# A change to a kernel

A Trainium2 kernel in raw Bass. Each change is traced through the code before it is run; then its result is given, and at the end why.

## The inputs

The reference program's inputs, by name, type and shape:

~~~text
L0_attn_a_x: float32 [8, 512, 128]
L0_attn_a_Wq: float32 [128, 128]
L0_attn_a_bq: float32 [128]
L0_attn_a_Wk: float32 [128, 128]
L0_attn_a_bk: float32 [128]
L0_attn_a_Wv: float32 [128, 128]
L0_attn_a_bv: float32 [128]
L0_attn_a_Wo: float32 [128, 128]
L0_attn_a_bo: float32 [128]
L0_attn_a_rel_emb: float32 [32, 16]
L0_attn_b_Wq: float32 [128, 128]
L0_attn_b_bq: float32 [128]
L0_attn_b_Wk: float32 [128, 128]
L0_attn_b_bk: float32 [128]
L0_attn_b_Wv: float32 [128, 128]
L0_attn_b_bv: float32 [128]
L0_attn_b_Wp: float32 [128, 128]
L0_attn_b_bp: float32 [128]
L0_ffn_gate_w: float32 [128, 8]
L0_ffn_gate_b: float32 [8]
L0_ffn_w1: float32 [8, 128, 512]
L0_ffn_b1: float32 [8, 512]
L0_ffn_w2: float32 [8, 512, 128]
L0_ffn_b2: float32 [8, 128]
L0_ffn_ws1: float32 [128, 512]
L0_ffn_bs1: float32 [512]
L0_ffn_ws2: float32 [512, 128]
L0_ffn_bs2: float32 [128]
~~~

## The kernel

This version passes the check below. Parts that the changes do not touch are left out, as marked.

~~~python
from contextlib import ExitStack
import concourse.bass as bass
from concourse import mybir
F32 = mybir.dt.float32
F32R = mybir.dt.float32r
BF16 = mybir.dt.bfloat16
F16 = mybir.dt.float16
ALU = mybir.AluOpType
ACT = mybir.ActivationFunctionType
AX = mybir.AxisListType
P = 128
NB, SEQ, D = 8, 512, 128
KB = SEQ // P
NBLK = NB * KB
H, HD = 16, 8
HH = H // 2
NGRP = H // 4
E, NE, HID = 8, 9, 512
HC = HID // P
BUCKETS, MAX_DIST = 32, 128
NV = 3 * P
EPS = 1e-5
MASK = -1e30
SCALE = float(HD) ** -0.5
QRUNS = [(0, 0, 3), (1, 0, 2), (2, 0, 1)]
KRUNS = [(0, 1, 3), (0, 1, 2), (0, 0, 1)]
# ... lines 27 to 33 stand in the diff
PFREE = {0: -2, 1: -1, 2: 0, 7: 1, 11: 2, 14: 3}
SPLITS = 3
ROUTED = (2 * NB * SEQ + E * (SEQ - 1)) // SEQ
SLOTB = ROUTED * KB
TILES = ROUTED + NB
MID = NB * SEQ // 2
PW = SEQ + (SEQ - P) + P + (SEQ - 2 * P)
PCOL = {0: (0, 0), 1: (SEQ, P), 3: (2 * SEQ - P, 3 * P), 2: (2 * SEQ, 2 * P)}
ROWBANKS = [[(3, 0, 512)], [(2, 0, 384), (0, 384, 128)], [(1, 0, 256)]]
COLBANKS = [[(0, 0, 512)], [(1, 0, 384), (3, 384, 128)], [(2, 0, 256)]]
def settle(eng, passed):
    eng.sem_inc(passed, 1)
class Core:
    def __init__(self, nc, ctx, prefix, clear=False):
        self.nc, self.ctx, self.prefix, self.sems = nc, ctx, prefix, [] if clear else None
        if clear:
            ctx.callback(self.clear)
# ... lines 51 to 53 left out
    def sb(self, name, shape, dt=F32):
        return self.ctx.enter_context(self.nc.sbuf_tensor(f"{self.prefix}_{name}", shape, dt))
    def bank(self, name, dt=F32):
        return self.ctx.enter_context(self.nc.psum_tensor(f"{self.prefix}_{name}_ps", [P, 2048 // (4 if dt == F32 else 2)], dt))
    def sem(self, name):
        if self.sems is None:
            return self.ctx.enter_context(self.nc.semaphore(f"{self.prefix}_{name}"))
        self.sems.append(self.nc.alloc_semaphore(f"{self.prefix}_{name}"))
        return self.sems[-1]
def load_constants(nc, ctx, x, resid, ident, identb, half_power, loaded):
    c = Core(nc, ctx, "init")
    zeroed, made = c.sem("zeroed"), c.sem("made")
    block = ctx.enter_context(nc.Block())
    rows = x.rearrange("b (k p) d -> p (b k) d", p=P)
    @block.sync
    def _(sp):
        for sem, blocks in zip(loaded, (slice(0, KB), slice(KB, NBLK))):
            sp.dma_start(resid[:, blocks, :], rows[:, blocks, :]).then_inc(sem, 16)
    @block.gpsimd
    def _(pool):
        nc.gpsimd.memset(half_power[:], -0.5)
        nc.gpsimd.memset(ident[:], 0.0).then_inc(zeroed, 1)
        nc.gpsimd.memset(identb[:], 0.0).then_inc(zeroed, 1)
        pool.wait_ge(zeroed, 2)
        for m in (ident, identb):
            nc.gpsimd.affine_select(out=m[:], in_=m[:], compare_op=ALU.not_equal, fill=1.0, base=0,
# ... lines 80 to 97 stand in the diff
        sp.dma_start(self.hot, self.onehot.rearrange("t b n -> b t n")).then_inc(self.s["rel_loaded"], 16)
# ... lines 99 to 121 stand in the diff
            self.nc.tensor.matmul(bank[0:H, 0:NV], self.rel, self.hot[:, t, :], start=True,
                                  stop=True).then_inc(self.s["vec_full"], 1)
    def make_vectors(self, dve):
        nc, vec, parts, done = self.nc, self.vec, self.parts, [0]
        def link(ins):
            done[0] += 1
            ins.then_inc(self.s["vec_chain"], 1)
            dve.wait_ge(self.s["vec_chain"], done[0])
        dve.wait_ge(self.s["vec_full"], 2)
        link(nc.vector.tensor_copy(self.far, self.up[0:H, NV - 1:NV]))
        for t, bank in enumerate((self.up, self.down)):
            ins = nc.vector.tensor_scalar(vec[:, t, :], bank[0:H, 0:NV], self.far[:, 0:1], SCALE, ALU.subtract, ALU.mult)
# ... lines 134 to 163 stand in the diff
        nc = self.nc
        nc.gpsimd.memset(self.keymask[:], 0.0).then_inc(self.zeroed, 1)
        nc.gpsimd.memset(self.rowmask[:], 0.0).then_inc(self.zeroed, 1)
        pool.wait_ge(self.zeroed, 2)
        nc.gpsimd.affine_select(out=self.keymask[:], in_=self.keymask[:], compare_op=ALU.is_ge, fill=MASK, base=0,
                                pattern=[[1, P]], channel_multiplier=-1).then_inc(self.made, 1)
        nc.gpsimd.affine_select(out=self.rowmask[:, 3 * P:], in_=self.rowmask[:, 3 * P:], compare_op=ALU.is_ge,
                                fill=MASK, base=0, pattern=[[-1, P]], channel_multiplier=1).then_inc(self.made, 1)
# ... lines 172 to 179 stand in the diff
              wsplit=None, pending=None):
    with ExitStack() as ctx:
        c = Core(nc, ctx, name, clear=relative is not None)
        scale = 1.0 if relative else SCALE
        qs = [c.sb(f"qs{i}", [P, H, SEQ], BF16) for i in range(2)]
        ks = [c.sb(f"ks{i}", [P, H, SEQ], BF16) for i in range(2)]
        wt = {n: c.sb(n, [P, D]) for n in ("wq", "wk", "wv", "wo")}
        bias_q, bias_k = c.sb("bias_q", [P, 1]), c.sb("bias_k", [P, 1])
        bias_qs = c.sb("bias_qs", [P, 1])
        bias_v, bias_o = c.sb("bias_v", [P, D]), c.sb("bias_o", [P, D])
# ... lines 190 to 194 left out
        xnT = [c.sb(f"xnT{i}", [P, SEQ]) for i in range(2)]
        xh, xl = c.sb("xh", [P, SEQ], F32R), c.sb("xl", [P, SEQ], F32R)
        wh, wl = ({n: c.sb(n + m, [P, D], F32R) for n in ("wq", "wk")} for m in "hl")
        qk32 = [c.sb(f"qk32_{i}", [P, SEQ]) for i in range(2)]
        rest = [c.sb(f"rest{i}", [P, SEQ]) for i in range(2)]
        qkp = [c.sb(f"qkp{i}", [P, 3, SEQ], BF16) for i in range(2)]
        vaug = [c.sb(f"vaug{i}", [P, KB, H, 32]) for i in range(2)]
        rowmax = c.sb("rowmax", [P, H, KB])
        max_rest = c.sb("max_rest", [P, 2, KB, HH])
        mparts = c.sb("mparts", [P, KB, 3, HH], BF16)
        mT = c.sb("mT", [3 * HH, SEQ], BF16)
        prob = [c.sb(f"prob{i}", [P, PW]) for i in range(NPB)]
        osb = [c.sb(f"osb{i}", [P, SEQ]) for i in range(2)]
        rsum = c.sb("rsum", [P, KB * 4])
        ctxn = c.sb("ctxn", [P, KB, H, HD])
        ctxT = c.sb("ctxT", [P, SEQ])
        if whole is not None:
            pair = c.sb("pair", [P, 2, HID])
        if pending is not None:
            yrows, slotu, share = pending
            yg = c.sb("yg", [P, NB, 2, KB, D])
        row_ps = [c.bank(f"row{i}") for i in range(3)]
# ... lines 217 to 223 stand in the diff
        names += [f"yg{b}_full" for b in range(NB)] if pending is not None else []
        s = {n: c.sem(n) for n in names}
        block = ctx.enter_context(nc.Block())
        SLOTS = [(1, "turn_ctx", 3, "old"), (2, "turn_out", 0, "old"), (3, "project", 0, "old"), (4, "turn_x", 0, "new2"),
                 (5, "turn_max", 1, "cur"), (6, "q", 0, "new2"), (7, "k", 0, "new2"), (8, "turn_ctx", 0, "cur"),
                 (9, "turn_ctx", 1, "cur"), (10, "v", 0, "new"), (11, "turn_max", 0, "new"), (13, "turn_ctx", 2, "cur")]
        def valid(b, which):
            n = {"old": b - 1, "cur": b, "new": b + 1, "new2": b + 2}[which]
            return 0 <= n < NB
# ... lines 233 to 249 left out
        def work_uses(kind_b, base, slot):
            for n, u in enumerate(uses[kind_b]):
                if u[0] == slot:
                    yield u, base + n
        def earlier(like, base, what, arg):
            before = uses[like - 1]
            at = [n for n, u in enumerate(before) if u[1:3] == (what, arg)][0]
            return base - len(before) + at
        def number_of(like, base, what, arg):
            return base + [n for n, u in enumerate(uses[like]) if u[1:3] == (what, arg)][0]
        def batch_of(b, which):
            return b + {"old": -1, "cur": 0, "new": 1, "new2": 2}[which]
        @block.sync
        def _(sp):
            tables.load(sp)
            for n in ("wq", "wk", "wv", "wo"):
                sp.dma_start(wt[n][:], w[n]).then_inc(s["w_loaded"], 16)
            sp.dma_start(bias_q[:], w["bq"].unsqueeze(1)).then_inc(s["w_loaded"], 16)
            sp.dma_start(bias_k[:], w["bk"].unsqueeze(1)).then_inc(s["w_loaded"], 16)
            sp.dma_start(bias_v[:], w["bv"].partition_broadcast(P)).then_inc(s["w_loaded"], 16)
            sp.dma_start(bias_o[:], w["bo"].partition_broadcast(P)).then_inc(s["w_loaded"], 16)
            def load_half(m, par, half):
                heads = slice(HH * half, HH * (half + 1))
                for which, (dst, runs) in enumerate(((qs[par], QRUNS), (ks[par], KRUNS))):
                    sp.wait_ge(s[f"{'qk'[which]}_written"], (m + 1) * 48)
                    t = 0
                    for first, stride, count in runs:
                        of = scratch[par, which, first:first + (count if stride else 1), :, heads, :]
                        if not stride:
                            of = of.broadcast_to([count, HD, HH, SEQ])
                        of = of.rearrange("t d h n -> t d (h n)")
                        sp.dma_start(dst[HD * t:HD * (t + count), heads, :], of).then_inc(s[f"half{half}_loaded{par}"], 16)
                        t += count
            def clear_max(par, half):
                sp.dma_start(qs[par][MROW:MROW + 3, HH * half:HH * (half + 1), :], zeros).then_inc(s[f"half{half}_loaded{par}"], 16)
            def load_max(number, par, half, stored):
                sp.wait_ge(s["m_stored"], stored)
                sp.dma_start(qs[par][MROW:MROW + 3, HH * half:HH * (half + 1), :],
                             maxima[half].rearrange("(a h) q -> a h q", a=3)).then_inc(s["m_loaded"], 16)
# ... lines 289 to 298 left out
            def step(b, like, base):
                par = like % 2
                if 0 <= like < NB:
                    load_max(number_of(like, base, "turn_max", 1), par, 1, b * 32 + 32)
                next_weights(b * SPLITS, like, 0)
                if 0 <= like + 2 < NB:
                    m = b + 2
                    for part in range(3):
                        for which in range(2):
                            sp.wait_ge(s[f"part_{'qk'[which]}"], m * 3 + part + 1)
                            sp.dma_start(scratch[par, which, part].rearrange("d h n -> h d n"),
                                         qkp[which][:, part]).then_inc(s[f"{'qk'[which]}_written"], 16)
# ... lines 311 to 316 stand in the diff
                    if like >= 0:
                        sp.wait_ge(s["col_full"], b * (3 * H) + 3 * HH)
                    clear_max(par, 0)
                    load_half(m, par, 0)
                    if like == -2:
                        tables.store(sp)
                        tables.spread_rows(sp)
                if 0 <= like < NB - 1:
                    load_max(number_of(like, base, "turn_max", 0), 1 - par, 0, b * 32 + 48)
                next_weights(b * SPLITS + 1, like, 1)
                if 0 <= like + 2 < NB:
                    if like >= 0:
                        sp.wait_ge(s["col_full"], b * (3 * H) + 3 * H)
# ... lines 330 to 334 left out
                if like == -2:
                    tables.spread_keys(sp)
# ... lines 337 to 343 left out
        def _(pool):
            def step(b, like, base):
# ... lines 346 to 349 left out
                if 0 <= like + 2 < NB:
                    m = b + 2
                    pool.wait_ge(s["ln_mv"], m + 1)
                    settle(pool, passed["pool"])
                    nc.gpsimd.tensor_scalar(var_eps[:], meanvar[:, :, 1], EPS, None, ALU.add).then_inc(s["ln_eps"], 1)
                    pool.wait_ge(s["ln_eps"], m + 1)
                    nc.gpsimd.tensor_tensor(rstd[:], var_eps[:], half_power[:], ALU.pow).then_inc(s["ln_rstd"], 1)
                    if like == -2:
                        pool.wait_ge(s["w_loaded"], 128)
                        nc.gpsimd.tensor_scalar(bias_qs[:], bias_q[:], scale, None, ALU.mult).then_inc(s["bq_scaled"], 1)
                        nc.gpsimd.memset(qs[0][:].bitcast(F32), 0.0).then_inc(s["q_set"], 1)
# ... lines 361 to 366 left out
                    for part in range(2):
                        pool.wait_ge(s["part_q"], m * 3 + part + 1)
                        src, dst = ((qk32, rest), (rest, qk32))[part]
                        nc.gpsimd.tensor_tensor(dst[0][:], src[0][:], qkp[0][:, part], ALU.subtract).then_inc(s["rest_q"], 1)
                    if like == -2:
                        gather_rows(1, 1, 2)
                        nc.gpsimd.memset(qs[1][:].bitcast(F32), 0.0).then_inc(s["q_set"], 1)
                        tables.zero_far(pool)
                    pool.wait_ge(s["xn_ready"], m + 1)
                    for k in range(KB):
                        ins = nc.gpsimd.tensor_tensor(resid[:, bass.ds(m * KB + k, 1), :].squeeze(1),
                                                      resid[:, bass.ds(m * KB + k, 1), :].squeeze(1),
# ... lines 379 to 388 left out
            def gather_rows(n, first, last):
                if pending is None:
                    return
                for r in range(first, last):
                    for k in range(KB):
                        at = r * NBLK + KB * n + k
                        nc.gpsimd.indirect_dma_start(
                            out=yg[:, n, r, k, :], out_offset=None, in_=yrows,
                            in_offset=bass.IndirectOffsetOnAxis(ap=slotu[:, at:at + 1], axis=0)).then_inc(s[f"yg{n}_full"], 16)
            def split_weights(n):
                pool.wait_ge(s["raw_loaded"], n * 16 + 16)
                settle(pool, passed["pool"])
                nc.gpsimd.tensor_copy(pair[:, 0].bitcast(F32R), pair[:, 1]).then_inc(s["raw_high"], 1)
                pool.wait_ge(s["raw_high"], n + 1)
                nc.gpsimd.tensor_tensor(pair[:, 1].bitcast(F32R), pair[:, 1], pair[:, 0], ALU.subtract).then_inc(s["raw_low"], 1)
            run(pool, step)
        @block.tensor
# ... lines 406 to 411 stand in the diff
                    if not (isinstance(n, int) and n == 0 and h == 0):
                        pe.wait_ge(s["row_read"], n * (3 * H) + 3 * (h - 1) + i + 1)
                    for blk, col, width in held:
                        ins = nc.tensor.matmul(row_ps[i][:, col:col + width], qs[par][:, h, P * blk:P * (blk + 1)],
                                               ks[par][:, h, 0:width], start=True, stop=True)
                    ins.then_inc(s["row_full"], 1)
            def cols(b, par, h):
                if h % HH == 0:
                    pe.wait_ge(s["m_loaded"], b * 32 + (h // HH + 1) * 16)
                for i, held in enumerate(COLBANKS):
                    if not (isinstance(b, int) and b == 0 and h == 0):
                        pe.wait_ge(s["exp_done"], b * (3 * H) + 3 * (h - 1) + i + 1)
                    for n, (blk, col, width) in enumerate(held):
# ... lines 425 to 434 stand in the diff
                if not (isinstance(b, int) and b == 0 and g == 0):
                    pe.wait_ge(s["out_read"], b * NGRP + g)
                for j in (0, 1, 2, 3):
                    pcol, q0 = PCOL[j]
                    for t in range(4):
                        h = 4 * g + t
                        ins = nc.tensor.matmul(out_ps[32 * t:32 * (t + 1), q0:SEQ], vaug[par][:, j, h, :],
                                               prob[PBUF[h]][:, pcol:pcol + SEQ - q0],
                                               start=(j == 0), stop=(j == 3), skip_group_check=True)
                ins.then_inc(s["pv_done"], 1)
            def use(u, number, b, par):
                _, what, arg, which = u
                n = batch_of(b, which)
                npar = (par + {"old": 1, "cur": 0, "new": 1, "new2": 0}[which]) % 2
                if not (isinstance(number, int) and number == 0):
                    pe.wait_ge(s["work_read"], number)
                if what == "turn_x":
                    pe.wait_ge(s["xn_ready"], n + 1)
                    for k in range(KB):
                        ins = nc.tensor.transpose(work[:, P * k:P * (k + 1)], xn[:, k, :], ident[:])
                elif what in "qk":
                    if what == "q":
                        if isinstance(n, int) and n == 0:
                            pe.wait_ge(s["w_split"], 2)
                        pe.wait_ge(s["xl_ready"], n + 1)
                    for m, (left, right) in enumerate(((wh, xh), (wh, xl), (wl, xh))):
# ... lines 461 to 465 left out
                elif what == "turn_max":
                    pe.wait_ge(s["m_split"], 2 * n + arg + 1)
                    view = work[0:3 * HH, :].bitcast(BF16)
                    for k in range(KB):
                        ins = nc.tensor.transpose(view[:, P * k:P * (k + 1)],
                                                  mparts[:, k].rearrange("p a h -> p (a h)"), identb[:])
                elif what == "turn_ctx":
                    pe.wait_ge(s["out_read"], n * NGRP + arg + 1)
                    for k in range(KB):
                        ins = nc.tensor.transpose(work[:, P * k:P * (k + 1)], osb[arg % 2][:, P * k:P * (k + 1)], ident[:])
                elif what == "turn_out":
                    for k in range(KB):
                        ins = nc.tensor.transpose(work[:, P * k:P * (k + 1)],
                                                  ctxn[:, k].rearrange("p h d -> p (h d)"), ident[:])
# ... lines 480 to 484 left out
            def step(b, like, base):
                par = like % 2
                if like == -1:
                    tables.banks_free(pe)
                if like == 0:
                    tables.keys_ready(pe)
                for h in range(H):
                    if 0 <= like < NB:
                        cols(b, par, h)
                    if 0 <= like + 1 < NB:
                        rows(b + 1, 1 - par, h)
# ... lines 496 to 501 left out
                    if like == -2 and h == 2:
                        tables.look_up(pe)
            run(pe, step)
        @block.scalar
        def _(act):
# ... lines 507 to 510 left out
            def probabilities(b, h):
                if h in PFREE and not (isinstance(b, int) and b * NGRP + PFREE[h] <= 0):
                    act.wait_ge(s["pv_done"], b * NGRP + PFREE[h])
                for i in range(3):
                    act.wait_ge(s["col_full"], b * (3 * H) + 3 * h + i + 1)
                    width = sum(x[2] for x in COLBANKS[i])
                    nc.scalar.activation(prob[PBUF[h]][:, SEQ * i:SEQ * i + width], col_ps[i][:, 0:width],
# ... lines 518 to 521 left out
            def read(u, number, b, par):
                _, what, arg, which = u
                n = batch_of(b, which)
                npar = (par + {"old": 1, "cur": 0, "new": 1, "new2": 0}[which]) % 2
# ... lines 526 to 531 left out
                elif what == "q":
                    ins = nc.scalar.activation(qk32[0][:], work[:], ACT.Identity, bias=bias_qs[:], scale=scale)
                elif what == "k":
                    ins = nc.scalar.activation(qk32[1][:], work[:], ACT.Identity, bias=bias_k[:])
                elif what == "turn_max":
                    if not (isinstance(n, int) and n == 0 and arg == 0):
                        act.wait_ge(s["m_stored"], n * 32 + 16 * arg)
                    nc.scalar.copy(mT[:], work[0:3 * HH, :].bitcast(BF16)[:, 0:SEQ]).then_inc(s["work_read"], 1)
                    act.wait_ge(s["work_read"], number + 1)
                    act.dma_start(maxima[arg], mT[:]).then_inc(s["m_stored"], 16)
# ... lines 542 to 545 left out
            def round_part(b, like, base, h):
                for which, first in ((0, 6), (1, 7)):
# ... lines 548 to 551 left out
                    if part == 0:
                        act.wait_ge(s["work_read"], number_of(like, base, "qk"[which], 0) + 1)
                        if not (isinstance(m, int) and m == 0):
                            act.wait_ge(s[f"{'qk'[which]}_written"], m * 48)
                    else:
                        act.wait_ge(s[f"rest_{'qk'[which]}"], m * 2 + part)
                    src = (qk32[which], rest[which], qk32[which])[part]
                    nc.scalar.copy(qkp[which][:, part], src[:]).then_inc(s[f"part_{'qk'[which]}"], 1)
# ... lines 560 to 574 left out
        def _(dve):
# ... lines 576 to 593 left out
            def mix(n):
# ... lines 595 to 597 left out
                for r in range(2):
                    for k in range(KB):
                        at = KB * n + k
# ... lines 601 to 604 left out
            def maxima(n, h):
                for i, held in enumerate(ROWBANKS):
                    dve.wait_ge(s["row_full"], n * (3 * H) + 3 * h + i + 1)
                    settle(dve, passed["dve"])
                    for blk, col, width in held:
                        bias = tables.row_bias(h, width)
# ... lines 611 to 613 left out
            def split_max(n, half, turned):
                src = rowmax[:, HH * half:HH * (half + 1), :].rearrange("p h k -> p k h")
                dve.wait_ge(s["row_read"], n * (3 * H) + 3 * HH * (half + 1))
                at = n * 8 + 4 * half
# ... lines 618 to 620 left out
                dve.wait_ge(s["m_chain"], at + 1)
                nc.vector.scalar_tensor_tensor(max_rest[:, 0], src, -1.0, mparts[:, :, 0, :], ALU.mult,
                                               ALU.subtract).then_inc(s["m_chain"], 1)
                dve.wait_ge(s["m_chain"], at + 2)
                nc.vector.tensor_copy(mparts[:, :, 1, :], max_rest[:, 0]).then_inc(s["m_chain"], 1)
                dve.wait_ge(s["m_chain"], at + 3)
                nc.vector.tensor_tensor(max_rest[:, 1], max_rest[:, 0], mparts[:, :, 1, :], ALU.subtract).then_inc(s["m_chain"], 1)
                dve.wait_ge(s["m_chain"], at + 4)
                nc.vector.tensor_copy(mparts[:, :, 2, :], max_rest[:, 1]).then_inc(s["m_split"], 1)
            def read(u, number, b, par):
                _, what, arg, which = u
                n = batch_of(b, which)
                npar = (par + {"old": 1, "cur": 0, "new": 1, "new2": 0}[which]) % 2
                if what == "turn_ctx":
                    dve.wait_ge(s["work_full"], number + 1)
                    turned = work[:].rearrange("p (x c) -> p x c", c=32)
                    count = n * NGRP + arg
                    nc.vector.reciprocal(rsum[:], turned[:, :, HD]).then_inc(s["r_ready"], 1)
                    dve.wait_ge(s["r_ready"], count + 1)
# ... lines 640 to 644 left out
                elif what == "turn_x":
                    dve.wait_ge(s["work_read"], number + 1)
                    nc.vector.tensor_tensor(xl[:], xnT[npar][:], xh[:].bitcast(F32), ALU.subtract).then_inc(s["xl_ready"], 1)
                elif what == "v":
                    dve.wait_ge(s["work_full"], number + 1)
                    bias = bias_v[:].rearrange("p (h d) -> p h d", d=HD).unsqueeze(1).broadcast_to([P, KB, H, HD])
# ... lines 651 to 653 left out
                elif what == "project":
                    dve.wait_ge(s["work_full"], number + 1)
                    dve.wait_ge(s["bias_added"], n + 1)
                    rows = resid[:, bass.ds(n * KB, KB), :]
                    ins = nc.vector.tensor_tensor(rows, work[:].rearrange("p (k d) -> p k d", d=D), rows, ALU.add)
                    ins.then_inc(s["work_read"], 1)
            def rest_of_k(m, part):
                if 0 <= part < 2:
                    dve.wait_ge(s["part_k"], m * 3 + part + 1)
                    src, dst = ((qk32, rest), (rest, qk32))[part]
                    nc.vector.tensor_tensor(dst[1][:], src[1][:], qkp[1][:, part], ALU.subtract).then_inc(s["rest_k"], 1)
            MIX_AT = {0: 2, 4: 3, 6: 4, 9: 5, 13: 6}
            def prepare():
# ... lines 667 to 672 left out
                nc.vector.memset(ks[1][:].bitcast(F32), TWO_ONES).then_inc(s["k_set"], 1)
            def step(b, like, base):
                par = like % 2
                if like < 0:
                    if loaded:
                        dve.wait_ge(loaded[like + 2], 16)
# ... lines 679 to 681 left out
                if like == -2:
                    dve.wait_ge(s["w_high"], 2)
                    for n in ("wq", "wk"):
                        nc.vector.tensor_tensor(wl[n][:], wt[n][:], wh[n][:].bitcast(F32), ALU.subtract).then_inc(s["w_split"], 1)
                if like == NB - 1:
                    split_max(b, 1, earlier(like, base, "turn_max", 0))
                for h in range(H):
# ... lines 689 to 708 left out
                    if like == -2 and h == 0:
                        nc.vector.memset(ks[0][:].bitcast(F32), TWO_ONES).then_inc(s["k_set"], 1)
# ... lines 711 to 713 left out
def ffn(nc, name, resid, ident, half_power, w, xrows, yrows, wsplit, share, slotu, early, out=None):
    with ExitStack() as ctx:
# ... lines 716 to 734 left out
        before, ones = c.sb("before", [P, P], BF16), c.sb("ones", [P, P], BF16)
# ... lines 736 to 742 left out
        high, low = c.sb("high", [P, 2 * NBLK]), c.sb("low", [P, 2 * NBLK])
# ... lines 744 to 752 left out
        bias = [c.sb(f"bias{i}", [P, HC + 1]) for i in range(3)]
# ... lines 754 to 771 left out
        s = {n: c.sem(n) for n in names}
# ... lines 773 to 777 left out
        def halves(j):
# ... lines 779 to 790 left out
        CHUNK = NBLK // 2
# ... lines 792 to 795 left out
        def _(sp):
# ... lines 797 to 800 left out
            sp.dma_start(shared_bias[:], w["bias"][0]).then_inc(s["shared_loaded"], 16)
            into = xrows.rearrange("(b k p) d -> p b k d", p=P, k=KB)
            for b in range(NB):
                sp.wait_ge(s["xn_ready"], b + 1)
                sp.dma_start(into[:, b], xn[b % 2][:]).then_inc(s[f"xn_stored{b % 2}"], 16)
# ... lines 806 to 817 left out
            def load_bias(j):
                e = expert_of(j)
                sp.dma_start(bias[j % 3][:], w["bias"][bass.ds(e, 1)].squeeze(0)).then_inc(s[f"bias{j % 3}_full"], 16)
# ... lines 821 to 845 left out
            if out is not None:
                rows = out.rearrange("b (k p) d -> p (b k) d", p=P)
                for b in range(NB):
                    sp.wait_ge(s["shared_added"], b + 1)
                    sp.wait_ge(s["mixed"], 2 * b + 2)
                    sp.dma_start(rows[:, blocks(b), :], resid[:, blocks(b), :]).then_inc(s["out_stored"], 16)
                sp.wait_ge(s["out_stored"], 16 * NB)
        @block.gpsimd
        def _(pool):
            def rstds(b):
# ... lines 856 to 858 left out
                nc.gpsimd.tensor_tensor(rstd[:, b % 2], var_eps[:, b % 2], half_power[:], ALU.pow).then_inc(s["ln_rstd"], 1)
            def rank(b):
                count = 4 * b
                def link(ins):
                    nonlocal count
                    count += 1
                    ins.then_inc(s["rank_chain"], 1)
                    pool.wait_ge(s["rank_chain"], count)
# ... lines 867 to 921 left out
            def low_of_shared(b):
                pool.wait_ge(s["xh_ready"], b + 1)
                nc.gpsimd.tensor_tensor(xl[b % 2][:], xnT[:, tokens(b)], xh[b % 2][:].bitcast(F32),
                                        ALU.subtract).then_inc(s["xl_ready"], 1)
            def ids(q):
                at, first = slice(CHUNK * q, CHUNK * (q + 1)), CHUNK * q % NBLK
# ... lines 928 to 954 left out
        def _(pe):
# ... lines 956 to 971 left out
            def ranks():
# ... lines 973 to 975 left out
                nc.tensor.matmul(rank_ps, before[:], chosen[:].rearrange("p n e -> p (n e)"), start=True, stop=False,
                                 skip_group_check=True)
# ... lines 978 to 1007 left out
            def weights_loaded(i, which):
                if is_shared(i):
                    pe.wait_ge(s["shared_loaded"], 48)
                else:
                    j = i - routed_at
                    pe.wait_ge(s[f"{which}_{j % 2}_full"], 16 * uses_of(j, 2))
            def hidden(i):
                weights_loaded(i, "w1")
                into = weights(i)[0]
# ... lines 1017 to 1087 left out
        def _(act):
# ... lines 1089 to 1112 left out
            def bias_of(i, loaded=False):
# ... lines 1114 to 1118 left out
                if loaded:
                    act.wait_ge(s[f"bias{j % 3}_full"], 16 * uses_of(j, 3))
                return bias[j % 3]
            def activated(i):
                bias_of(i, True)
                for k in range(HC):
# ... lines 1125 to 1127 left out
                    nc.scalar.activation(hid[k][:], hid_ps[k][:], ACT.Gelu, bias=bias_of(i)[:, k:k + 1]).then_inc(s["gelu_done"], 1)
# ... lines 1129 to 1132 left out
            def biased(i):
# ... lines 1134 to 1136 left out
                nc.scalar.activation(outT[i % 2][:], out_ps[:], ACT.Identity,
                                     bias=bias_of(i)[:, HC:HC + 1]).then_inc(s["outT_ready"], 1)
            def exponent(half):
                act.wait_ge(s["gap_ready"], half + 1)
                nc.scalar.activation(ratio[:, halves(half)], gap[:, halves(half)], ACT.Exp).then_inc(s["ratio_ready"], 1)
# ... lines 1142 to 1178 left out
        def _(dve):
            chained = [0]
            def link(ins):
                chained[0] += 1
                ins.then_inc(s["top_chain"], 1)
                dve.wait_ge(s["top_chain"], chained[0])
# ... lines 1185 to 1202 left out
            def logits(b):
                dve.wait_ge(s["logit_full"], b + 1)
                nc.vector.tensor_tensor(logit[:, blocks(b), :], logit_ps.rearrange("p (k e) -> p k e", e=E),
                                        gate_b[:].unsqueeze(1).broadcast_to([P, KB, E]), ALU.add).then_inc(s["logit_read"], 1)
                dve.wait_ge(s["logit_read"], b + 1)
                mine = logit[:, blocks(b), :]
                nc.vector.tensor_tensor(beats[:, blocks(b)], mine.unsqueeze(2).broadcast_to([P, KB, E, E]),
                                        mine.unsqueeze(3).broadcast_to([P, KB, E, E]), ALU.is_ge).then_inc(s["compared"], 1)
            HB = NBLK // 2
            def choose(half):
                at = halves(half)
# ... lines 1214 to 1218 left out
                nc.vector.tensor_tensor(chosen[:, at, :], top2[:, 0, at], top2[:, 1, at], ALU.add).then_inc(s["chosen_ready"], 1)
            def top_gap(half):
                at = halves(half)
# ... lines 1222 to 1224 left out
                nc.vector.tensor_tensor(gap[:, at], top[:, 1, at], top[:, 0, at], ALU.subtract).then_inc(s["gap_ready"], 1)
# ... lines 1226 to 1242 left out
            def hots(q):
                at = slice(CHUNK * q, CHUNK * (q + 1))
# ... lines 1245 to 1250 left out
            def experts():
                link(nc.vector.tensor_tensor(end_of[:], first_of[:], tiles_of[:], ALU.add))
                link(nc.vector.tensor_tensor(shares_of[:], end_of[:].unsqueeze(1).broadcast_to([P, ROUTED, E]), tile_no[:], ALU.is_le))
                link(nc.vector.tensor_reduce(expert[:], shares_of[:], AX.X, ALU.add))
                link(nc.vector.tensor_scalar(expert[:], expert[:], float(E - 1), 1.0, ALU.min, ALU.add))
                nc.vector.tensor_copy(experti[:], expert[:]).then_inc(s["expert_ready"], 1)
            def shares():
                dve.wait_ge(s["ratio_ready"], 2)
                link(nc.vector.tensor_scalar(wsum[:], ratio[:], 1.0, None, ALU.add))
                link(nc.vector.reciprocal(share[:, 0], wsum[:]))
                link(nc.vector.tensor_tensor(share[:, 1], ratio[:], share[:, 0], ALU.mult))
            def low_part(i):
# ... lines 1263 to 1266 left out
                nc.vector.tensor_tensor(xl[i % 2][:], whole, xh[i % 2][:].bitcast(F32), ALU.subtract).then_inc(s["xl_ready"], 1)
            def split(i, k):
# ... lines 1269 to 1276 left out
                nc.vector.tensor_tensor(hl[i % 2][:, k, :], hid[k][:], hh[i % 2][:, k, :].bitcast(F32),
                                        ALU.subtract).then_inc(s["h_split"], 1)
            def bring_back(i):
                dve.wait_ge(s["back_full"], i + 1)
                if is_shared(i):
                    b = i - shared_at
                    rows = resid[:, blocks(b), :].rearrange("p k d -> p (k d)")
                    dve.wait_ge(s["xn_ready"], b + 1)
                    nc.vector.tensor_tensor(rows, back_ps[:], rows, ALU.add).then_inc(s["shared_added"], 1)
# ... lines 1286 to 1290 left out
            def mix(b):
                dve.wait_ge(s["shared_added"], b + 1)
                dve.wait_ge(s[f"yg{b % 3}_full"], 16 * 2 * KB * uses_of(b, 3))
                for r in range(2):
                    for k in range(KB):
                        n = KB * b + k
                        ins = nc.vector.scalar_tensor_tensor(resid[:, n, :], yg[b % 3][:, r, k, :], share[:, r, n:n + 1],
                                                             resid[:, n, :], ALU.mult, ALU.add)
# ... lines 1299 to 1349 left out
                if tile_low is not None and tile_low < TILES:
                    low_part(tile_low)
                tile(i)
                if i == routed_at:
                    low_part(i + 1)
                if i in MIXES:
                    mix(MIXES[i])
            bring_back(TILES - 2)
            bring_back(TILES - 1)
# ... lines 1359 to 1365 stand in the diff
        ident = ctx.enter_context(nc.sbuf_tensor("ident", [P, P], F32))
        identb = ctx.enter_context(nc.sbuf_tensor("identb", [P, P], BF16))
        half_power = ctx.enter_context(nc.sbuf_tensor("half_power", [P, KB], F32))
        zeros = nc.dram_tensor("zeros", (3, HH, SEQ), BF16, kind="Internal").ap()
        share = ctx.enter_context(nc.sbuf_tensor("share", [P, 2, NBLK], F32))
        slotu = ctx.enter_context(nc.sbuf_tensor("slotu", [P, 2 * NBLK], mybir.dt.uint32))
        xrows = nc.dram_tensor("x_rows", (NB * SEQ, D), F32, kind="Internal").ap()
        yrows = nc.dram_tensor("y_rows", (ROUTED * SEQ, D), F32, kind="Internal").ap()
# ... lines 1374 to 1385 stand in the diff
                  pending=(yrows, slotu, share))
        ffn(nc, "g", resid, ident, half_power, f, xrows, yrows, wsplit, share, slotu, False, out)
def distance_onehot():
    import math
    import numpy as np
    n = np.maximum(np.stack([np.arange(NV) - (P - 1), 2 * P - 1 - np.arange(NV)]), 0)
    exact = BUCKETS // 2
    far = exact + (np.log(np.maximum(n, 1).astype(np.float32) / exact) / math.log(MAX_DIST / exact)
# ... lines 1394 to 1399 stand in the diff
    from concourse.bass_utils import run_bass_kernel_spmd
    nc = bacc.Bacc("TRN2", target_bir_lowering=False, num_devices=1)
    arrays = {}
    def given(name, a):
        a = np.ascontiguousarray(a)
        arrays[f"in_{name}"] = a
        return nc.dram_tensor(f"in_{name}", a.shape, mybir.dt.from_np(a.dtype), kind="ExternalInput").ap()
    def of(prefix, name):
        return np.asarray(inputs[f"L0_{prefix}_{name}"])
    x = given("x", of("attn_a", "x"))
    a = {n: given("a_" + n, of("attn_a", n.replace("w", "W")).T) for n in ("wq", "wk", "wv", "wo")}
    m = {n: given("b_" + n, of("attn_b", k)) for n, k in (("wq", "Wq"), ("wk", "Wk"), ("wv", "Wv"), ("wo", "Wp"))}
    for n in ("bq", "bk", "bv"):
        a[n], m[n] = given("a_" + n, of("attn_a", n)), given("b_" + n, of("attn_b", n))
    a["bo"], m["bo"] = given("a_bo", of("attn_a", "bo")), given("b_bo", of("attn_b", "bp"))
    w1 = np.concatenate([of("ffn", "ws1")[None], of("ffn", "w1")])
    w2 = np.concatenate([of("ffn", "ws2")[None], of("ffn", "w2")])
    b1 = np.concatenate([of("ffn", "bs1")[None], of("ffn", "b1")])
    b2 = np.concatenate([of("ffn", "bs2")[None], of("ffn", "b2")])
    w2 = w2.reshape(NE, HC, P, D).transpose(0, 2, 1, 3).reshape(NE, P, HID)
    bias = np.concatenate([b1.reshape(NE, HC, P).transpose(0, 2, 1), b2[:, :, None]], axis=2)
    f = {
        "gate_w": given("gate_w", of("ffn", "gate_w")), "gate_b": given("gate_b", of("ffn", "gate_b")),
        "whole": given("whole", np.stack([w1, w2], axis=1).reshape(2 * NE, P, HID)), "bias": given("bias", bias),
# ... lines 1424 to 1430 stand in the diff
~~~

## The check

Each version is built for the chip and then run in the instruction-level simulator with its race detector on. The run must end, and the outputs must be finite and agree with the reference within bounds. A version can fail by a data race, a semaphore race, a deadlock, NaN or inf, wrong values, a read of memory that it has not written, or a refusal by the build. The simulator fills memory that was never written with NaN and refuses most reads of bytes that still belong to an earlier tile.

## Change 1, to the kernel above

~~~diff
--- before.py
+++ after.py
@@ -27,7 +27,9 @@
 HALF_DMAS = len(QRUNS + KRUNS) + 1
 MROW = 96
 FAR = 113
-NEAR = P + FAR - 1
+TILE = 32
+NEAR = TILE + FAR - 1
+CORNER, CORNERS = 99, KB * (P // TILE - 1)
 TWO_ONES = float.fromhex("0x1.007f00p+0")
 NPB = 7
 PBUF = [0, 1, 2, 3, 4, 5, 6, 0, 1, 2, 3, 4, 5, 6, 2, 3]
@@ -80,18 +82,18 @@
                                     pattern=[[-1, P]], channel_multiplier=1).then_inc(made, 1)
 class RelativeTables:
     COPIES = 16
-    def __init__(self, nc, c, given, psum, room):
-        self.nc = nc
-        self.rel_emb, self.onehot, self.scratch = given
-        self.keyhigh = c.sb("keyhigh", [P, H, NEAR], BF16)
-        self.keylow = c.sb("keylow", [P, H, NEAR], F16)
+    def __init__(self, nc, c, given, psum, room, identb):
+        self.nc, self.identb = nc, identb
+        self.rel_emb, self.onehot, self.corner, self.scratch = given
+        self.keybias = c.sb("keybias", [P, H, NEAR], BF16)
+        self.stack = c.sb("stack", [P, TILE], BF16)
         self.rowbias = c.sb("rowbias", [P, H, SEQ], BF16)
         self.rel, self.far = room[0][0:BUCKETS, 0:H], room[1][0:H, 2 * NV:2 * NV + 1]
         self.hot = room[0][0:BUCKETS, H:H + 2 * NV].rearrange("b (t n) -> b t n", t=2)
         self.vec = room[1][0:H, 0:2 * NV].rearrange("h (t n) -> h t n", t=2)
-        self.parts = room[2][0:H, 0:3 * NV // 2].bitcast(BF16).rearrange("h (t n) -> h t n", t=3)
+        self.parts = room[2][0:H, 0:4 * NV // 2].bitcast(BF16).rearrange("h (t n) -> h t n", t=4)
         self.up, self.down = psum
-        names = "rel_loaded vec_full vec_chain vec_ready stored row_spread key_spread far_zeroed"
+        names = "rel_loaded vec_full vec_chain vec_ready stored row_spread key_spread far_zeroed spare_zeroed corner_loaded"
         self.s = {n: c.sem(n) for n in names.split()}
     def load(self, sp):
         sp.dma_start(self.rel, self.rel_emb).then_inc(self.s["rel_loaded"], 16)
@@ -99,23 +101,39 @@
     def store(self, sp):
         sp.wait_ge(self.s["vec_ready"], 1)
         dst = self.scratch.rearrange("t h c n -> h t c n")
-        for t in range(3):
+        for t in range(4):
             sp.dma_start(dst[:, t], self.parts[:, t, :].unsqueeze(1).broadcast_to([H, self.COPIES, NV])).then_inc(
                 self.s["stored"], 16)
-        sp.wait_ge(self.s["stored"], 48)
-    def spread(self, sp, t, tile, at, width, sem):
-        for a in range(P // self.COPIES):
+        sp.wait_ge(self.s["stored"], 64)
+    def spread(self, sp, t, tile, first, count, at, width, sem):
+        for a in range(count // self.COPIES):
             src = bass.AP(self.scratch.tensor, t * H * self.COPIES * NV + P - 1 - self.COPIES * a,
                           [[NV - 1, self.COPIES], [self.COPIES * NV, H], [1, width]])
-            into = slice(self.COPIES * a, self.COPIES * (a + 1))
+            into = slice(first + self.COPIES * a, first + self.COPIES * (a + 1))
             sp.dma_start(tile[into, :, at:at + width], src).then_inc(self.s[sem], 16)
     def spread_rows(self, sp):
-        self.spread(sp, 2, self.rowbias, 2 * P, 2 * P, "row_spread")
+        self.spread(sp, 3, self.rowbias, 0, P, 2 * P, 2 * P, "row_spread")
     def spread_keys(self, sp):
-        self.spread(sp, 0, self.keyhigh, 0, NEAR, "key_spread")
-        self.spread(sp, 1, self.keylow[:].bitcast(BF16), 0, NEAR, "key_spread")
+        for t in range(3):
+            self.spread(sp, t, self.keybias, TILE * t, TILE, 0, NEAR, "key_spread")
+    def load_corners(self, sp, q, k):
+        for which, tile in enumerate((q, k)):
+            sp.dma_start(tile[CORNER:CORNER + CORNERS, :, :],
+                         self.corner[which].unsqueeze(1).broadcast_to([CORNERS, H, SEQ])).then_inc(self.s["corner_loaded"], 16)
+    def corners_loaded(self, pe, par):
+        pe.wait_ge(self.s["corner_loaded"], 32 * (par + 1))
     def zero_far(self, pool):
-        self.nc.gpsimd.memset(self.rowbias[:, :, 0:2 * P], 0.0).then_inc(self.s["far_zeroed"], 1)
+        nc = self.nc
+        nc.gpsimd.memset(self.rowbias[:, :, 0:2 * P], 0.0).then_inc(self.s["far_zeroed"], 1)
+        pool.wait_ge(self.s["far_zeroed"], 1)
+        nc.gpsimd.memset(self.keybias[3 * TILE:, :, :], 0.0).then_inc(self.s["spare_zeroed"], 1)
+        pool.wait_ge(self.s["spare_zeroed"], 1)
+        nc.gpsimd.memset(self.stack[3 * TILE:, :], 0.0).then_inc(self.s["spare_zeroed"], 1)
+        for t in range(3):
+            at = slice(TILE * t, TILE * (t + 1))
+            pool.wait_ge(self.s["spare_zeroed"], 2 + t)
+            nc.gpsimd.tensor_copy(self.stack[at, :], self.identb[at, at]).then_inc(self.s["spare_zeroed"], 1)
+        pool.wait_ge(self.s["spare_zeroed"], 5)
     def look_up(self, pe):
         pe.wait_ge(self.s["rel_loaded"], 32)
         for t, bank in enumerate((self.up, self.down)):
@@ -134,30 +152,38 @@
         link(ins)
         nc.vector.memset(vec[:, 0, 0:P - 1], MASK)
         link(nc.vector.memset(vec[:, 1, 2 * P:], MASK))
-        nc.vector.tensor_copy(parts[:, 2, :], vec[:, 1, :])
-        link(nc.vector.tensor_copy(parts[:, 0, :], vec[:, 0, :]))
-        low = parts[:, 1, :].bitcast(F16)
-        link(nc.vector.tensor_tensor(low, vec[:, 0, :], parts[:, 0, :], ALU.subtract))
-        nc.vector.memset(low[:, 0:P - 1], 0.0).then_inc(self.s["vec_ready"], 1)
+        nc.vector.tensor_copy(parts[:, 3, :], vec[:, 1, :])
+        for t in range(2):
+            link(nc.vector.tensor_copy(parts[:, t, :], vec[:, 0, :]))
+            link(nc.vector.tensor_tensor(vec[:, 0, :], vec[:, 0, :], parts[:, t, :], ALU.subtract))
+        nc.vector.tensor_copy(parts[:, 2, :], vec[:, 0, :]).then_inc(self.s["vec_ready"], 1)
     def banks_free(self, pe):
         pe.wait_ge(self.s["vec_chain"], 2)
     def rows_ready(self, dve):
         dve.wait_ge(self.s["row_spread"], 16 * P // self.COPIES)
         dve.wait_ge(self.s["far_zeroed"], 1)
     def keys_ready(self, pe):
-        pe.wait_ge(self.s["key_spread"], 32 * P // self.COPIES)
-    def key_parts(self, h, width):
-        width = min(width, NEAR)
-        return [(self.keyhigh[:, h, 0:width], width), (self.keylow[:, h, 0:width], width)]
+        pe.wait_ge(self.s["key_spread"], 3 * 16 * TILE // self.COPIES)
+        pe.wait_ge(self.s["spare_zeroed"], 5)
+    def add_bias(self, bank, col, h, width):
+        for at in range(0, P, TILE):
+            wide = min(NEAR, width - at)
+            ins = self.nc.tensor.matmul(bank[at:at + TILE, col + at:col + at + wide], self.stack[:],
+                                        self.keybias[:, h, 0:wide], start=False, stop=True, skip_group_check=True)
+        return ins
     def row_bias(self, h, width):
         return self.rowbias[:, h, SEQ - width:]
 class CausalTables:
-    def __init__(self, nc, c):
-        self.nc = nc
+    def __init__(self, nc, c, identb):
+        self.nc, self.identb = nc, identb
         self.keymask = c.sb("keymask", [P, P], BF16)
         self.rowmask = c.sb("rowmask", [P, SEQ], BF16)
         self.zeroed, self.made = c.sem("mask_zeroed"), c.sem("mask_made")
     def load(self, sp):
+        pass
+    def load_corners(self, sp, q, k):
+        pass
+    def corners_loaded(self, pe, par):
         pass
     store = spread_rows = spread_keys = look_up = make_vectors = banks_free = load
     def zero_far(self, pool):
@@ -172,8 +198,9 @@
     def rows_ready(self, eng):
         eng.wait_ge(self.made, 2)
     keys_ready = rows_ready
-    def key_parts(self, h, width):
-        return [(self.keymask[:], P)]
+    def add_bias(self, bank, col, h, width):
+        return self.nc.tensor.matmul(bank[:, col:col + P], self.identb[:], self.keymask[:], start=False, stop=True,
+                                     skip_group_check=True)
     def row_bias(self, h, width):
         return self.rowmask[:, SEQ - width:]
 def attention(nc, name, resid, ident, identb, half_power, passed, w, relative, scratch, maxima, zeros, loaded, whole=None,
@@ -217,7 +244,7 @@
         col_ps = [c.bank(f"col{i}") for i in range(3)]
         out_ps = c.bank("out")
         work = c.bank("work")
-        tables = RelativeTables(nc, c, relative, row_ps[0:2], prob) if relative else CausalTables(nc, c)
+        tables = RelativeTables(nc, c, relative, row_ps[0:2], prob, identb) if relative else CausalTables(nc, c, identb)
         names = ("w_loaded zeros_stored q_set k_set v_set bq_scaled ln_stats ln_mv ln_eps ln_rstd xn_ready part_q part_k rest_q rest_k "
                  "q_written k_written half0_loaded0 half1_loaded0 half0_loaded1 half1_loaded1 row_full row_read m_chain m_split m_stored m_loaded col_full exp_done "
                  " pv_done out_read work_full work_read r_ready bias_added w_high w_split xl_ready raw_loaded raw_high raw_low halves_stored mixed").split()
@@ -311,6 +338,7 @@
                     if like < 0:
                         sp.wait_ge(s["q_set"], like + 3)
                         sp.wait_ge(s["k_set"], like + 3)
+                        tables.load_corners(sp, qs[par], ks[par])
                     if like == -2:
                         sp.dma_start(zeros, qs[0][0:3, 0:HH, :]).then_inc(s["zeros_stored"], 16)
                         sp.wait_ge(s["zeros_stored"], 16)
@@ -406,6 +434,8 @@
         def _(pe):
             pe.wait_ge(s["w_loaded"], 128)
             def rows(n, par, h):
+                if isinstance(n, int) and n < 2 and h == 0:
+                    tables.corners_loaded(pe, par)
                 if h % HH == 0:
                     pe.wait_ge(s[f"half{h // HH}_loaded{par}"], (n - par) * (HALF_DMAS * 8) + HALF_DMAS * 16)
                 for i, held in enumerate(ROWBANKS):
@@ -425,10 +455,9 @@
                         nc.tensor.matmul(col_ps[i][:, col:col + width], ks[par][:, h, P * blk:P * (blk + 1)],
                                          qs[par][:, h, P * blk:P * blk + width],
                                          start=(n == 0), stop=False, skip_group_check=True)
+                for i, held in enumerate(COLBANKS):
                     for blk, col, width in held:
-                        for bias, wide in tables.key_parts(h, width):
-                            ins = nc.tensor.matmul(col_ps[i][:, col:col + wide], identb[:], bias, start=False,
-                                                   stop=True, skip_group_check=True)
+                        ins = tables.add_bias(col_ps[i], col, h, width)
                     ins.then_inc(s["col_full"], 1)
             def values(b, par, g):
                 pe.wait_ge(s["exp_done"], b * (3 * H) + 12 * (g + 1))
@@ -1359,7 +1388,7 @@
             if out is not None:
                 for b in range(len(MIXES), NB):
                     mix(b)
-def hybrid(nc, x, a, m, f, rel_emb, onehot, out):
+def hybrid(nc, x, a, m, f, rel_emb, onehot, corner, out):
     nc.disable_value_cache = True
     with ExitStack() as ctx:
         resid = ctx.enter_context(nc.sbuf_tensor("resid", [P, NBLK, D], F32))
@@ -1374,12 +1403,12 @@
         wsplit = nc.dram_tensor("w_halves", (2 * NE, P, 2, HID), F32, kind="Internal").ap()
         scratch = nc.dram_tensor("qk_parts", (2, 2, 3, HD, H, SEQ), BF16, kind="Internal").ap()
         maxima = nc.dram_tensor("maxima", (2, 3 * HH, SEQ), BF16, kind="Internal").ap()
-        vectors = nc.dram_tensor("bias_vectors", (3, H, 16, NV), BF16, kind="Internal").ap()
+        vectors = nc.dram_tensor("bias_vectors", (4, H, 16, NV), BF16, kind="Internal").ap()
         loaded = [ctx.enter_context(nc.semaphore(n)) for n in ("first_loaded", "rest_loaded")]
         passed = {n: ctx.enter_context(nc.semaphore(n + "_passed")) for n in ("dve", "pool")}
         with ExitStack() as first:
             load_constants(nc, first, x, resid, ident, identb, half_power, loaded)
-        attention(nc, "a", resid, ident, identb, half_power, passed, a, (rel_emb, onehot, vectors), scratch, maxima, zeros, loaded,
+        attention(nc, "a", resid, ident, identb, half_power, passed, a, (rel_emb, onehot, corner, vectors), scratch, maxima, zeros, loaded,
                   f["whole"], wsplit)
         ffn(nc, "f", resid, ident, half_power, f, xrows, yrows, wsplit, share, slotu, True)
         attention(nc, "m", resid, ident, identb, half_power, passed, m, None, scratch, maxima, zeros, None,
@@ -1394,6 +1423,15 @@
                    * (BUCKETS - exact)).astype(np.int32)
     bucket = np.where(n < exact, n, np.minimum(far, BUCKETS - 1))
     return (bucket[:, None, :] == np.arange(BUCKETS)[None, :, None]).astype(np.float32)
+def corner_rows():
+    import numpy as np
+    rows = np.zeros((2, KB, P // TILE - 1, KB, P // TILE, TILE), np.float32)
+    for j in range(KB):
+        for t in range(1, P // TILE):
+            rows[0, j, t - 1, j, t - 1] = MASK
+            rows[1, j, t - 1, j, t:] = 1.0
+    halves = (rows.reshape(2, CORNERS, SEQ).view(np.uint32) >> 16).astype(np.uint16)
+    return halves.view(np.float32)
 def kernel(**inputs):
     import numpy as np
     import concourse.bacc as bacc
@@ -1424,7 +1462,8 @@
     }
     rel_emb = given("rel_emb", of("attn_a", "rel_emb"))
     onehot = given("onehot", distance_onehot())
+    corner = given("corner", corner_rows()).bitcast(BF16)
     out = nc.dram_tensor("out", (NB, SEQ, D), F32, kind="ExternalOutput").ap()
-    hybrid(nc, x, a, m, f, rel_emb, onehot, out)
+    hybrid(nc, x, a, m, f, rel_emb, onehot, corner, out)
     r = run_bass_kernel_spmd(nc, [arrays], core_ids=[0])
     return r.results[0]["out"]
~~~

### Trace

1. Hunks in order.
 - Constants: `TILE = 32`, `NEAR` 240 to 144, `CORNER, CORNERS = 99, 12`.
 - `RelativeTables`: bf16 `keybias` and `stack` replace `keyhigh`/`keylow`; `parts` has four rows; new semaphores `spare_zeroed`, `corner_loaded`.
 - `store`/`spread`: four tables, `stored` 64, row table index 3, three key tables on partitions 32t; new `load_corners`, `corners_loaded`; longer `zero_far`.
 - `make_vectors`: three bf16 parts with in-place residuals. `keys_ready` counts change; `add_bias` replaces `key_parts`.
 - `CausalTables`: stubs and `add_bias`.
 - SP calls `load_corners`; PE `rows` waits; `cols` splits into two loops.
 - `vectors` DRAM (4,...), new `corner` input from `corner_rows`.

2. Space and views. `keyhigh` and `keylow` took 2·16·240·2 = 15360 bytes a partition; `keybias` takes 4608 and `stack` 64, so SBUF use falls. `parts` covers 4·384/2 = 768 words of a `prob` tile whose `PW` is 512+384+128+256 = 1280. It bitcasts to 1536 bf16 = 4·384. Fits.

3. Does `make_vectors` read something before it lands? `link` waits after every linked instruction. The t=0 copy is linked, then the residual `vec - parts0` in place is linked, then t=1 likewise, and `parts[:, 2]` carries `vec_ready`. The `parts[:, 3]` copy reads `vec[:, 1]`, whose last memset is linked, and later links follow it on the strictly FIFO Vector queue. Masked entries: -1e30, remainder about 2.6e26, then smaller; each is finite in bf16, so the old F16 zeroing is not needed. The three parts sum to the mask.

4. Spread indices. Keys: partition p = 16a+i with a in 0..1, column n reads index 127-16a-i+n. Lowest 96, highest 127+143 = 270, below 384. Index below 127 is mask, so n<p is masked. For p=31, n=143 the distance is 112; beyond it `FAR` = 113 gives zero after subtraction. Rows: highest 127+255 = 382. `stored` has 4·16 = 64. `key_spread` gets 3·2·16 = 96, and the wait is 3·16·32//16 = 96; `row_spread` gets 8·16 = 128, its wait. All are totals.

5. `zero_far` and `stack`. `far_zeroed` 1, memset of `keybias[96:]` makes `spare_zeroed` 1, memset of `stack[96:]` 2, copies at waits 2, 3, 4 end at 5. Copies write partitions 0..95 from diagonal blocks of `identb`, same partitions in and out. SP's spreads write `keybias` 0..95, disjoint from the memset. Every partition of both operands therefore has a writer, and `keys_ready` waits for 96 and 5 before the first `cols` at `like == 0`. No unwritten operand bytes remain.

6. Does `add_bias` compute the right bias? Out[m] = sum over t of `keybias[32t+m]`, the three parts. Output `bank[at:at+32, col+at:...]` starts at 0/32/64/96, legal column tiles by the Trainium skill's TensorE page. Block 3 width 128: `wide` = 128, 96, 64, 32, ending at col+128. Block 0 width 512: 144 each, ending at col+240. Keys in subtile `at` with queries before `at` get no table mask, so the corner rows must give it.

7. `corner_rows`: for block j and t=1..3, row j·3+t-1 has q = MASK at subtile t-1 of block j and k = 1 at subtiles t.. of block j. A query in subtile 0 and key in subtile 2: only row t=1 has q nonzero there and k is 1, so MASK. Query subtile 2, key subtile 1: row t=3 has k from 3 only, so 0. Different blocks: one factor is 0. Halves (2,12,512) of uint16 view as float32 (2,12,256); `bitcast(BF16)` restores 512. Words such as 0x3f803f80 are not NaN. The mask is right, and the same terms in `rows` only add to `rowbias` masks.

8. Row placement. q/k parts use HD·6 = 48 rows, maxima use 96..98, corners 99..110. Rows 99..110 held 0 in `qs` and 1.0 in `ks`, so no earlier meaning is lost; `clear_max` and `load_max` touch only 96..98. `load_corners` follows waits on `q_set` and `k_set` at like+3, the waits that guard the half loads too, so the memsets come first.

9. Is `corner_loaded >= 32` met by the wrong DMAs? Four DMAs share the semaphore, and the skill's DMA page warns that a later one can fill an earlier count. SP issues the second pair in step -1, after `part_q` of m=1 reaches 4..6. That needs ACT's `round_part` of batch 1, after `work_read` of its q, which needs PE's q matmul for batch 1. In step -1 PE runs `rows(0, 0, 0)` at h=0, with the wait for 32, before q. So the second pair cannot be issued before the first wait passes. The parity: like -1 gives par 1, hence 1-par = 0, n=0, wait 32. Next, n=1, par 1, wait 64, the total. The first-trip tests on `b == 0` elsewhere show that b is an int at like 0; the body of `run` is left out.

10. Does the split `cols` change ordering? All `exp_done` waits and score matmuls for the three banks come first, then biases, `col_full` after each bank's last bias. Score matmuls in each bank: n=0 starts and clears the bank, n=1 writes other columns with clear bits, then biases accumulate on set bits. Matmuls complete in program order, so one increment covers all four column tiles. Waiting for `exp_done` of h-1 depends on `col_full` of h-1 and `pv_done` of values issued earlier, so no cycle forms.

11. `CausalTables.add_bias` keeps one matmul of `identb` with `keymask` at col..col+128, one instruction per block; `load_corners` and `corners_loaded` have matching signatures. `corner` is passed through `hybrid` and unpacked as the third of four. Two more semaphores are allocated; the total cannot be formed.

12. Nothing found fails. The riskiest new access is PE's read of `qs[0]`/`ks[0]` corner rows under a shared DMA semaphore, closed by SP's `part_q` wait preceding the second `load_corners`. The forecast is a pass, with some doubt for the unseen `run` lines.

Verdict before the run: it passes the check (chance of passing: 83 in 100).

### Result

The version passed the check. It also gave the right result on a Trainium2 chip.

## Why change 1 passed

A near version failed with a data race:

~~~text
RaceCondition: Serialization hazard (Pool instruction with Q7 core 0 reading SBUF partitions 64-79 then Pool instruction with Q7 core 4 reading SBUF partitions 64-79): the earlier instruction is Pool instruction #24 and engine Pool is only synchronized with Pool instructions through #23 when the current instruction issues; two Q7 cores both reading, or both writing, the same 16 SBUF partitions at the same time can corrupt data and hang the Pool engine (seen on trn2 hardware). Make the Pool engine wait for the earlier instruction's completion before it issues the current one.
Earlier instruction:
[cut]
~~~

From that version to this one:

~~~diff
--- before.py
+++ after.py
@@ -134,4 +134,5 @@
             pool.wait_ge(self.s["spare_zeroed"], 2 + t)
             nc.gpsimd.tensor_copy(self.stack[at, :], self.identb[at, at]).then_inc(self.s["spare_zeroed"], 1)
+        pool.wait_ge(self.s["spare_zeroed"], 5)
     def look_up(self, pe):
         pe.wait_ge(self.s["rel_loaded"], 32)
~~~

The weakest place is the end of `zero_far`. The copies into `self.stack` start at partitions 0, 32 and 64, and Pool's cores are counted from the operand's start. At t=2, core 0 handles 64-79; in an instruction starting at partition 0, core 4 does.

Inside the loop, `pool.wait_ge(self.s["spare_zeroed"], 2 + t)` holds each copy until the previous Pool write has completed. After the loop, only `pool.wait_ge(self.s["spare_zeroed"], 5)` covers the last copy: two memsets and three copies make 5.

The near version lacks exactly that line. Its message has core 0, then core 4, reading 64-79, with Pool synchronized only through #23 when #24 is the earlier instruction. #24 is likely the t=2 copy reading `self.identb[at, at]`, the only printed Pool read starting at 64. The later one is likely the `resid` `tensor_tensor` after `zero_far`; its wait on `xn_ready` does not wait for the copy. The message does not name either by its line.

The deciding rule, no two cores both reading or both writing the same 16 partitions at once, comes from the message. The Trainium skill's GPSIMD page says only that consecutive Pool instructions are no barrier between cores, with stale reads as its case.

The trace in hindsight. The forecast was right, but the trace did not close the risk that the near version shows. Step 5 decides here: it counts to 5 correctly and checks writers and PE's wait, yet does not test which Pool core handles partitions 64-79 or what follows the last copy on Pool. Step 12 names the corner rows as riskiest and so passes over that wait.

Recounted: 15360 and 4608 bytes, indices 270 and 382, semaphore totals 64, 96 and 128.

Step 9 rests on left-out lines of PE's `step` for the place of the q matmul, besides `run`. The pass settles its doubt for the simulator; the chip run gave the right result.

To carry over. When Pool instructions are added on operands that start at a partition other than 0, recompute which core handles which 16 partitions and check that Pool itself waits for each one, the last included, before its next instruction with another start.
